# A change to a kernel

A Trainium2 kernel in raw Bass. Each change is traced through the code before it is run; then its result is given, and at the end why.

## The inputs

From the reference program:

~~~python
kernel_name = 'mk_adj_preln_d4_adj_r2_5cfa3b'
~~~

The reference program's inputs, by name, type and shape:

~~~text
x: float32 [8, 1024, 128]
adj: int32 [8, 1024, 1024]
L0_gnn_W: float32 [256, 128]
L0_gnn_b: float32 [128]
L1_gnn_W: float32 [128, 128]
L1_gnn_a: float32 [256, 1]
L2_gnn_W: float32 [128, 128]
L2_gnn_a: float32 [256, 1]
L3_gnn_Wq: float32 [128, 128]
L3_gnn_bq: float32 [128]
L3_gnn_Wk: float32 [128, 128]
L3_gnn_bk: float32 [128]
L3_gnn_Wv: float32 [128, 128]
L3_gnn_bv: float32 [128]
L3_gnn_Wo: float32 [128, 128]
L3_gnn_bo: float32 [128]
~~~

## The kernel

This version passes the check below. Parts that the changes do not touch are left out, as marked.

~~~python
import concourse.bass as bass
from concourse import mybir
from contextlib import ExitStack
F32 = mybir.dt.float32
BF16 = mybir.dt.bfloat16
FP8 = mybir.dt.float8e4
I32 = mybir.dt.int32
U32 = mybir.dt.uint32
ALU = mybir.AluOpType
ACT = mybir.ActivationFunctionType
AX = mybir.AxisListType.X
B, N, C = 8, 1024, 128
P = 128
T = N // P
HALF = N // 2
S = 25
ROUNDS = (S + 7) // 8
WB = 4
# ... lines 19 to 21 left out
PAIRS = T // 2
# ... lines 23 to 36 left out
ADD_TILES = ((0, 3), (3, 6), (6, 8))
# ... lines 38 to 42 left out
LOADS = 16
FOLDS = 5
PIECES = 2 * ROUNDS + 2
# ... lines 46 to 60 stand in the diff
    return not not_first(g)
class Chain:
    def __init__(self, count, g, n=0):
        self.sem, self.count, self.g, self.n = count.sem, count, g, n
    def next(self):
        self.n += 1
        assert self.n <= self.count.per
        return self.count.of(self.g, self.n)
def build(nc, x, adj, W0, b0, W1, a1, W2, a2, Wq, bq, Wk, bk, Wv, bv, Wo, bo, out):
    ctx = ExitStack()
    with ctx:
        def sb(name, shape, dt=F32):
# ... lines 73 to 80 stand in the diff
        onesb = sb("onesb", [P, P], BF16)
        wbase = sb("wbase", [P, NW])
        bitw = sb("bitw", [P, JW])
        wgt = sb("wgt", [P, JW], BF16)
        wbit = sb("wbit", [P, 2, WB], I32)
        identbig = sb("identbig", [P, P], BF16)
        ones3 = sb("ones3", [3, N], BF16)
        zrow = sb("zrow", [1, C])
        w0 = sb("w0", [P, 2, C])
        bcol = sb("bcol", [P, 2])
        bcol3 = sb("bcol3", [P, 2, 4], BF16)
        brow3 = sb("brow3", [3, 2, C], BF16)
# ... lines 93 to 101 left out
        hA = sb("hA", [P, T, C])
        hTA = sb("hTA", [P, N])
        adjk = sb("adjk", [P, 2, N], I32)
# ... lines 105 to 112 left out
        idx = sb("idx", [P, 2, T, S], U32)
        rows = sb("rows", [P, 2, S * C])
        agg = sb("agg", [P, 2, C])
        aggT = sb("aggT", [P, C])
        lnA = sb("lnA", [P, T, 12])
        xB = sb("xB", [P, T, C])
        outT = sb("outT", [P, 2, N])
# ... lines 120 to 126 left out
        ecol = sb("ecol", [P, T], BF16)
# ... lines 128 to 139 left out
        U1 = sb("U1", [P, T * N])
# ... lines 141 to 145 left out
        U2 = sb("U2", [P, 4 * N])
        Z = U2[:, 0:2 * N].rearrange("p (b n) -> p b n", b=2)
        NS = U2[:, 2 * N:3 * N]
        y = U2[:, 3 * N:4 * N]
        ye = U2[:, N:2 * N]
        qkr = U2[:, 2 * N:4 * N].rearrange("p (b n) -> p b n", b=2)
        PT3 = U2[:, :].rearrange("p (b h n) -> p b h n", b=2, h=2 * GH)
        att = U2[:, 0:N]
        attT = U2[:, N:2 * N]
        xo = U2[:, 3 * N:4 * N].rearrange("p (t c) -> p t c", t=T)
        parts = sb("parts", [P, 2, 3, N], BF16)
        junk_add = parts[:, 0, 0:2, :]
        junk_first = U2[:, 0:N].bitcast(BF16).rearrange("p (b n) -> p b n", b=2)
        vaug = sb("vaug", [P, T, H, VW])
# ... lines 160 to 165 stand in the diff
        def banks(b):
            return ps[:, b:b + 2, :].rearrange("p b n -> p (b n)")
        def bankb(b):
# ... lines 169 to 171 left out
        def mbank(jt):
            return (ABANK, OUTB)[jt % 2]
        ABANK = 7
        OUTB = 4
        MXB = 5
# ... lines 177 to 181 left out
        s_setact = sem("s_setact")
        s_zero = sem("s_zero")
        s_ready = sem("s_ready")
# ... lines 185 to 190 stand in the diff
        adjT_full = count("adjT_full", T)
        adjT_made = count("adjT_made", T)
        words_full = count("words_full", T)
        key_based = count("key_based", T)
        key_made = count("key_made", T)
# ... lines 196 to 210 stand in the diff
        mT_full = count("mT_full", T)
        mT_made = count("mT_made", T)
        erow_full = count("erow_full", 1)
        erow_ready = count("erow_ready", 1)
        ch_mb = count("ch_mb", 3)
# ... lines 216 to 276 left out
        def _(sp):
# ... lines 278 to 289 left out
            def load_x(g, par, done):
                if done is not None:
                    sp.wait_ge(abank_dve.sem, abank_dve.of(done, T))
                apart(sp)
                sp.dma_start(x0[:, par, :, :], x[g, :, :].rearrange("(t p) c -> p t c", p=P)).then_inc(x_loaded.sem, 16)
            def load_adj(g, t):
                if t >= 2:
                    sp.wait_ge(adjb_made.sem, adjb_made.of(g, t - 1))
# ... lines 298 to 304 stand in the diff
            def load_stacks(g):
                sp.wait_ge(pv_full.sem, pv_full.of(g, 2 * len(ADD_TILES)))
                apart(sp)
                for h in range(H):
                    sp.dma_start(stackk[KQ:KS, h, :], ones3[:, :]).then_inc(stacked[h].sem, 16)
                for h in range(H):
                    for n, (side, part) in enumerate(PART_ORDER):
                        if h == 0 and side == 1:
                            continue
                        if h == 0 and n < 4:
                            sp.wait_ge(qk_act.sem, qk_act.of(g, (2, 5, 6, 8)[n]))
                        elif h == 0:
                            sp.wait_ge(qk_dve.sem, qk_dve.of(g, (6, 8)[n - 4]))
                        elif h == 1 and n == 1:
                            sp.wait_ge(qk_act.sem, qk_act.of(g, 8))
                            sp.wait_ge(qk_dve.sem, qk_dve.of(g, 8))
                        for m, term in enumerate(TERMS):
                            if term[side] == part:
                                sp.dma_start((stackq, stackk)[side][m * D:(m + 1) * D, h, :],
                                             parts[h * D:(h + 1) * D, side, part, :]).then_inc(stacked[h].sem, 16)
            def store_last(g):
                sp.wait_ge(xo_ready.sem, xo_ready.before(g, 1))
                sp.dma_start(out[g - 1, :, :].rearrange("(t p) c -> p t c", p=P), xo).then_inc(o_stored.sem, 16)
            def store(g):
                sp.wait_ge(xo_ready.sem, xo_ready.of(g, 1))
                sp.dma_start(out[g, :, :].rearrange("(t p) c -> p t c", p=P), xo).then_inc(o_stored.sem, 16)
            def first(a, n):
                load_adj(a, 0)
                load_x(a, 0, None)
                load_adj(a, 1)
                for dst, src in loads:
                    sp.dma_start(dst, src).then_inc(s_wload, 16)
                sp.wait_ge(s_const, 1)
                for b in range(2):
                    sp.dma_start(hscr[b][N:N + 1, :], zrow[:, :]).then_inc(s_zero, 16)
                store_h(a, 0)
                load_adj(a, 2)
# ... lines 342 to 349 stand in the diff
                    load_x(n, par, g)
                    load_adj(n, 0)
                    load_adj(n, 1)
                if not_first(g):
                    store_last(g)
                if n is not None:
                    for t in range(2, T - 2):
                        load_adj(n, t)
                    store_h(n, par)
                load_stacks(g)
                if n is not None:
                    for t in range(T - 2, T):
                        load_adj(n, t)
            graphs(sp, first, both)
            store(B - 1)
            sp.wait_ge(o_stored.sem, 16 * B)
        @block.gpsimd
        def _(pool):
# ... lines 368 to 383 stand in the diff
                    apart(pool)
# ... lines 385 to 391 stand in the diff
                    gather(a, 1 - par)
            graphs(pool, lambda a, n: gather(a, 0), both)
        @block.vector
        def _(dve):
# ... lines 396 to 399 left out
            V.memset(ones3[:, :], 1.0)
            V.memset(bigb[:, :], BIG)
            V.memset(ps[:, OUTB, :], 0.0)
# ... lines 403 to 411 stand in the diff
            each = ident[:, :].rearrange("p (w b) -> p w b", b=WB)
            V.scalar_tensor_tensor(out=bitw[:, :], in0=each[:, :, 0], scalar=2.0, in1=each[:, :, 1], op0=ALU.mult,
# ... lines 414 to 421 left out
            def prepare_weights():
# ... lines 423 to 425 left out
                V.tensor_tensor(bcol[:, :], bcol[:, :], bcol3[:, :, 0], ALU.subtract).then_inc(ch_bias, 1)
# ... lines 427 to 435 left out
                V.tensor_copy(brow3[:, :, :], bankb(3)[0:3, 0:2 * C].rearrange("p (t n) -> p t n", t=2)).then_inc(bias_rows, 1)
# ... lines 437 to 454 left out
            def row_scales(ch, st):
# ... lines 456 to 465 left out
                V.tensor_scalar(r.bitcast(I32), w.bitcast(I32), -0.5, float(0x5f3759df), ALU.mult, ALU.add).then_inc(ch.sem, 1)
# ... lines 467 to 479 left out
            def stats_A(g, par):
                dve.wait_ge(x_loaded.sem, x_loaded.of(g, 16))
                if not_first(g):
                    dve.wait_ge(hA_ready.sem, hA_ready.before(g, 1))
# ... lines 484 to 486 left out
            def norm_rows_A(g, par):
                stats_A(g, par)
                scales_A(g)
# ... lines 490 to 523 left out
            def list_places(g, q):
                ch = Chain(list_steps, g, 2 * (q * TK + TOPS + 1))
                spread = lambda v: v.rearrange("p (w a) -> p w a", a=1).broadcast_to([P, 8 * ROUNDS, WB])
                along = lambda v: v.rearrange("p (a b) -> p a b", a=1).broadcast_to([P, 8 * ROUNDS, WB])
                bit, place = ([bits[:, u, n, :].rearrange("p (w b) -> p w b", b=WB) for u in range(2)] for n in range(2))
                for u in range(2):
                    dve.wait_ge(ch.sem, ch.next())
                    V.tensor_tensor(bit[u], spread(wint[:, u, 0, :]), along(wbit[:, 0, :]), ALU.bitwise_and).then_inc(ch.sem, 1)
                for u in range(2):
                    dve.wait_ge(ch.sem, ch.next())
                    V.tensor_tensor(place[u], spread(wint[:, u, 1, :]), along(wbit[:, 1, :]), ALU.subtract).then_inc(ch.sem, 1)
                for u in range(2):
                    dve.wait_ge(ch.sem, ch.next())
                    V.scalar_tensor_tensor(out=key2[:, u, :].rearrange("p (w b) -> p w b", b=WB), in0=bit[u], scalar=0.0,
                                           in1=place[u], op0=ALU.is_gt, op1=ALU.mult).then_inc(ch.sem, 1)
            def list_vals(g, q, r):
                eight_more(Chain(list_steps, g, 2 * (q * TK + TOPS + 4 + 2 * r)), vals, key2, r, None, 8 * WB * (r + 1))
            def list_idx(g, q, par):
                ch = Chain(list_steps, g, 2 * (q * TK + TK - 1))
                for u in range(2):
                    dve.wait_ge(ch.sem, ch.next())
                    V.tensor_scalar(idx[:, par, 2 * q + u, :], vals[:, u, 0:S], -1.0, float(N), ALU.mult,
                                    ALU.add).then_inc(idx_ready.sem, 1)
# ... lines 547 to 559 left out
            def fold_rows(g, t, part):
                ch = Chain(ch_fold, g, t * (FOLDS - 1) + (0, 1, 3)[part])
                r = rows[:, t % 2, :].rearrange("p (k c) -> p k c", k=S)
                if part == 0:
                    dve.wait_ge(gathered[t % 2].sem, gathered[t % 2].of(g, 16 * S * (t // 2 + 1)))
# ... lines 565 to 568 left out
                    dve.wait_ge(ch.sem, ch.next())
                    V.tensor_tensor(r[:, 0:3, :], r[:, 0:3, :], r[:, 3:6, :], ALU.max).then_inc(ch.sem, 1)
                else:
# ... lines 572 to 578 stand in the diff
                    V.tensor_tensor(agg[:, t % 2, :], r[:, 0, :], r[:, 1, :], ALU.max).then_inc(rows_used.sem, 1)
# ... lines 580 to 599 stand in the diff
                    dve.wait_ge(xo_ready.sem, xo_ready.before(g, 1))
                ch = Chain(ch_mb, g)
                dve.wait_ge(ch.sem, ch.next())
                V.tensor_scalar(nancol[:, :], ecol[:, :], HUGE, HUGE, ALU.mult, ALU.mult).then_inc(ch.sem, 1)
# ... lines 604 to 606 left out
            def norm_rows_B(g, l):
                if l == 0:
                    dve.wait_ge(abank_dve.sem, abank_dve.of(g, T))
# ... lines 610 to 627 left out
            def add_max(g, l):
# ... lines 629 to 648 left out
                V.tensor_tensor(c, s, m, ALU.subtract).then_inc(ch.sem, 1)
# ... lines 650 to 652 left out
                V.tensor_tensor(r, c, c3[:, :, 0], ALU.subtract).then_inc(ch.sem, 1)
# ... lines 654 to 656 left out
                V.tensor_tensor(c3[:, :, 2], r, c3[:, :, 1], ALU.subtract).then_inc(c_ready.sem, 1)
            def add_row(g, l):
                dve.wait_ge(c3_full.sem, c3_full.of(g, l + 1))
                V.tensor_copy(c3row[:, :], bankb(MXB)[0:3, :]).then_inc(c3row_ready.sem, 1)
            def add_logits(g, l, beside_tile):
                dve.wait_ge(ns_ready.sem, ns_ready.of(g, l + 1))
                for jt in range(T):
# ... lines 664 to 669 left out
                    V.scalar_tensor_tensor(out=Z[:, jt % 2, :], in0=NS, scalar=dcs[:, 0, jt:jt + 1],
                                           in1=banks(zbank(l, jt)), op0=ALU.max, op1=ALU.add).then_inc(z_ready.sem, 1)
                    beside_tile(jt)
            def add_out(g, l):
# ... lines 674 to 683 left out
                if l == 0:
# ... lines 685 to 693 left out
                    V.scalar_tensor_tensor(out=xB[:, :, :], in0=y.rearrange("p (t c) -> p t c", t=T), scalar=0.0,
                                           in1=xB[:, :, :], op0=ALU.max, op1=ALU.add).then_inc(ch.sem, 1)
                    dve.wait_ge(ch.sem, ch.next())
                    dve.wait_ge(ye_ready.sem, ye_ready.of(g, 1))
                    V.scalar_tensor_tensor(out=xB[:, :, :], in0=ye.rearrange("p (t c) -> p t c", t=T), scalar=1.0,
                                           in1=xB[:, :, :], op0=ALU.min, op1=ALU.add).then_inc(x_ready.sem, 1)
# ... lines 700 to 706 left out
            def qkv(g):
                def rest(side, n, after):
                    half = slice(n * HALF, (n + 1) * HALF)
                    dve.wait_ge(qk_act.sem, qk_act.of(g, after))
                    V.scalar_tensor_tensor(out=qkr[:, side, half], in0=ps[:, 2 - 2 * side + n, :], scalar=bqk[:, side:side + 1],
                                           in1=parts[:, side, 0, half], op0=ALU.add, op1=ALU.subtract).then_inc(qk_dve.sem, 1)
                def low(side, n, after):
                    half = slice(n * HALF, (n + 1) * HALF)
                    dve.wait_ge(qk_act.sem, qk_act.of(g, after))
                    V.tensor_tensor(parts[:, side, 2, half], qkr[:, side, half], parts[:, side, 1, half],
                                    ALU.subtract).then_inc(qk_dve.sem, 1)
# ... lines 718 to 731 left out
            def head_max(g, grp, middle):
# ... lines 733 to 759 left out
                V.scalar_tensor_tensor(out=r, in0=neg, scalar=-1.0, in1=m3[:, :, :, 0], op0=ALU.mult, op1=ALU.subtract).then_inc(ch.sem, 1)
# ... lines 761 to 763 left out
                V.tensor_tensor(m3[:, :, :, 2], r, m3[:, :, :, 1], ALU.subtract).then_inc(m_ready.sem, 1)
# ... lines 765 to 785 left out
            def stages(g, par, a, n):
# ... lines 787 to 865 left out
                ahead(reduce_rows, 0)
                ahead(make_key, 7, ABANK)
# ... lines 868 to 870 left out
                ahead(reduce_rows, 1)
                if a is None:
                    last_residual(y3_full.of(g, 1))
            def first(a, n):
                def pair(g, q, par):
# ... lines 876 to 891 stand in the diff
            graphs(dve, first, stages)
        @block.scalar
        def _(act):
            A = act
            def norm_A(g, par, t):
# ... lines 897 to 902 stand in the diff
                if t == T - 1:
                    op.then_inc(hA_ready.sem, 1)
            def apply_B(g, l, tiles):
                for t in tiles:
                    last = A.activation(xn[:, t, :], (xA if l == 0 else xB)[:, t, :], ACT.Identity,
                                        bias=lnB[:, t, 11:12], scale=lnB[:, t, 9:10])
# ... lines 909 to 919 left out
            def empties_row(g):
# ... lines 921 to 924 left out
                A.activation(erowb[:, :], bankb(ABANK)[0:1, :], ACT.Copy).then_inc(erow_ready.sem, 1)
            def adj_bits(g, t):
                act.wait_ge(adjk_loaded[t % 2].sem, adjk_loaded[t % 2].of(g, 16 * (t // 2 + 1)))
# ... lines 928 to 931 left out
                A.activation(adjb[:, :], adjk[:, t % 2, :], ACT.Copy).then_inc(adjb_made.sem, 1)
            def adj_T(g, t, bank):
# ... lines 934 to 938 left out
                A.activation(adjT[:, :], bankb(bank), ACT.Copy).then_inc(adjT_made.sem, 1)
            def evac_hA(g):
                for n in range(2):
                    act.wait_ge(hTA_full.sem, hTA_full.of(g, n + 1))
                    if n == 0:
                        if not_first(g):
                            act.wait_ge(l0_full.sem, l0_full.before(g, T))
                    A.activation(hTA[:, n * HALF:(n + 1) * HALF], ps[:, ABANK, :], ACT.Copy).then_inc(abank_act.sem, 1)
            def evac_agg(g, t):
                act.wait_ge(aggT_full.sem, aggT_full.of(g, t + 1))
                if t >= 1:
                    act.wait_ge(l0_full.sem, l0_full.of(g, t))
                A.activation(aggT[:, :], ps[:, ABANK, 0:P], ACT.Copy).then_inc(abank_act.sem, 1)
            def mask(g, t):
                if not_first(g):
                    act.wait_ge(mx_used.sem, mx_used.before(g, MXN - 2 * (T - 1 - t)))
                act.wait_ge(adjm_loaded[t % 2].sem, adjm_loaded[t % 2].of(g, 16 * (t // 2 + 1)))
                if t == 0 and not_first(g):
                    act.wait_ge(mT_full.sem, mT_full.before(g, T))
                A.activation(mb[:, t, :], adjm[:, t % 2, :], ACT.Copy, bias=-BIG, scale=BIG).then_inc(mb_made.sem, 1)
            def load_mask(g, t):
                if t >= 2:
                    act.wait_ge(mb_made.sem, mb_made.of(g, t - 1))
                elif not_first(g):
                    act.wait_ge(mb_made.sem, mb_made.before(g, T - 1 + t))
                apart(act)
                act.dma_start(adjm[:, t % 2, :], adj[g, t * P:(t + 1) * P, :]).then_inc(adjm_loaded[t % 2].sem, 16)
# ... lines 966 to 970 left out
            def take_x(g):
                act.wait_ge(abank_dve.sem, abank_dve.of(g, T))
                if not_first(g):
                    act.wait_ge(xo_ready.sem, xo_ready.before(g, 1))
                A.activation(xB[:, :, :], xA[:, :, :], ACT.Copy, bias=-1.0).then_inc(x_taken.sem, 1)
            def relu_T(g, l):
                if l == 0 and not_first(g):
                    act.wait_ge(otr_full.sem, otr_full.before(g, 2))
                for n in range(2):
                    act.wait_ge(hT_full.sem, hT_full.of(g, 2 * l + n + 1))
                    A.activation(hT[:, n * HALF:(n + 1) * HALF], ps[:, (0 if l else 2) + n, :], ACT.Relu).then_inc(hT_ready.sem, 1)
# ... lines 982 to 988 left out
            def add_rows_evac(g, l):
                act.wait_ge(ns_full.sem, ns_full.of(g, l + 1))
                A.activation(NS, banks(0 if l else 2), ACT.Copy).then_inc(ns_ready.sem, 1)
                if l == 1:
                    act.wait_ge(cs_full.sem, cs_full.of(g, 1))
                    A.activation(colsum[:, :], ps[0:1, OUTB, CS:CS + AW], ACT.Copy).then_inc(cs_ready.sem, 1)
            def add_exp(g, l, beside_tile):
                for jt in range(T):
# ... lines 997 to 999 left out
                    A.activation(PT[:, jt, :], Z[:, jt % 2, :], ACT.Exp, **kw).then_inc(pt_ready.sem, 1)
                    beside_tile(jt)
            def add_elu(g):
                act.wait_ge(ch_y.sem, ch_y.of(g, 2))
                A.activation(ye, y, ACT.Exp).then_inc(ye_ready.sem, 1)
            def qk_evac(g):
# ... lines 1006 to 1010 left out
                def mid(side, n, after):
                    half = slice(n * HALF, (n + 1) * HALF)
                    act.wait_ge(qk_dve.sem, qk_dve.of(g, after))
                    A.activation(parts[:, side, 1, half], qkr[:, side, half], ACT.Copy).then_inc(qk_act.sem, 1)
# ... lines 1015 to 1037 left out
            def out_copy(g, grp):
                act.wait_ge(pv3_done.sem, pv3_done.of(g, (grp + 1) * T))
                A.activation(sums3[:, grp, :], ps[:, OUTB, :], ACT.Copy).then_inc(out_evac.sem, 1)
# ... lines 1041 to 1052 left out
            def att_evac(g):
                act.wait_ge(attT_full.sem, attT_full.of(g, 1))
                A.activation(attT, banks(MXB), ACT.Copy).then_inc(attT_ready.sem, 1)
            def stages(g, par, a, n):
# ... lines 1057 to 1136 left out
                def masks(half):
                    if half == 0:
                        ahead(adj_bits, 7)
                    if half == 6:
                        ahead(adj_T, 7, ABANK)
                    if half == 14:
                        beside(empties_row)
                    if half in (1, 3, 5, 7, 9):
                        beside(mask, (half - 1) // 2 + 3)
                    if half in (0, 2, 4, 6):
                        beside(load_mask, half // 2 + 4)
                exps(g, 3, masks)
# ... lines 1149 to 1152 left out
                att_evac(g)
                beside(relu_T, 0)
            def first(a, n):
# ... lines 1156 to 1181 stand in the diff
                apply_first(a, 1)
            graphs(act, first, stages)
        @block.tensor
        def _(pe):
            M = pe.matmul
# ... lines 1187 to 1191 left out
            def words(g, t, bank):
                pe.wait_ge(adjT_made.sem, adjT_made.of(g, t + 1))
                for jt in range(T):
# ... lines 1195 to 1206 stand in the diff
                    pe.wait_ge(key_made.sem, key_made.of(g, t))
                pe.wait_ge(abank_dve.sem, abank_dve.of(a, done))
                word_T(g, t, ABANK)
            pe.wait_ge(s_setdve, 2)
            early_words(0, 0)
            early_words(0, 1)
            pe.wait_ge(s_wload, 16 * LOADS)
            pe.wait_ge(s_setdve, 3)
            for n in range(4):
                pe.transpose(ps[:, 0, n * P:(n + 1) * P], wnat[:, n, :], ident[:, :])
            for n in range(2):
                pe.transpose(bankb(3)[0:3, n * P:(n + 1) * P], bcol3[:, n, 0:3], identb[:, :])
            for l in range(2):
                last = pe.transpose(ps[:, 1, l * P:(l + 1) * P], wadd[l][:, 0:C], ident[:, :])
            last.then_inc(s_setpe, 1)
            pe.wait_ge(s_setdve, 4)
            for l in range(2):
                last = M(ps[:, 2, 2 * l:2 * l + 2], wtmp[:, l, :], aadd[l][:, :], start=True, stop=True)
# ... lines 1225 to 1230 stand in the diff
                    if n == 0:
                        if not_first(g):
                            pe.wait_ge(mT_made.sem, mT_made.before(g, T - 1))
                    else:
                        pe.wait_ge(abank_act.sem, abank_act.of(g, 1))
                    for t in range(4 * n, 4 * n + 4):
                        last = pe.transpose(ps[:, ABANK, (t % 4) * P:(t % 4 + 1) * P], hA[:, t, :], ident[:, :])
                    last.then_inc(hTA_full.sem, 1)
            def agg_T(g, t, lists_of=None, keys=0):
                if lists_of is not None:
                    pe.wait_ge(key_made.sem, key_made.of(lists_of, keys))
                pe.wait_ge(rows_used.sem, rows_used.of(g, t + 1))
                if t == 0:
                    pe.wait_ge(abank_act.sem, abank_act.of(g, 2))
                else:
                    pe.wait_ge(abank_dve.sem, abank_dve.of(g, t))
                pe.transpose(ps[:, ABANK, 0:P], agg[:, t % 2, :], ident[:, :]).then_inc(aggT_full.sem, 1)
            def agg_out(g, t):
                pe.wait_ge(abank_act.sem, abank_act.of(g, 3 + t))
                o = ps[:, ABANK, P:2 * P]
# ... lines 1251 to 1259 stand in the diff
                pe.wait_ge(ch_mb.sem, ch_mb.of(g, 1))
                pe.wait_ge(abank_dve.sem, abank_dve.of(g, T))
                for t in range(T):
                    last = pe.transpose(bankb(ABANK)[0:1, t * P:(t + 1) * P], ecol[:, t:t + 1], identb[:, :])
# ... lines 1264 to 1334 left out
            def add_attend(g, l, beside_tile):
                def bank(jt, n):
                    return ps[:, zbank(l, jt) + n, :]
                def masks(jt):
                    for n in range(2):
                        M(bank(jt, n), identbig[:, :], mT[:, jt, n * HALF:(n + 1) * HALF], start=True, stop=False)
# ... lines 1341 to 1349 left out
                def empty_sums(n):
                    t0, t1 = ADD_TILES[n]
# ... lines 1352 to 1501 left out
            def stages(g, par, a, n):
# ... lines 1503 to 1574 left out
                def turns(slot):
                    if slot == 8:
                        ahead(word_T_beside, 7, a, T)
                    if slot == 20:
                        ahead(words, 7, ABANK)
                    if slot == 36:
# ... lines 1581 to 1584 left out
                beside(mask_T, 1)
                beside(add_rows, 0)
                beside(mask_T, 2)
# ... lines 1588 to 1601 stand in the diff
_INS = ['x', 'adj', 'L0_gnn_W', 'L0_gnn_b', 'L1_gnn_W', 'L1_gnn_a', 'L2_gnn_W', 'L2_gnn_a', 'L3_gnn_Wq', 'L3_gnn_bq',
        'L3_gnn_Wk', 'L3_gnn_bk', 'L3_gnn_Wv', 'L3_gnn_bv', 'L3_gnn_Wo', 'L3_gnn_bo']
def kernel(**inputs):
# ... lines 1605 to 1616 left out
~~~

## The check

Each version is built for the chip and then run in the instruction-level simulator with its race detector on. The run must end, and the outputs must be finite and agree with the reference within bounds. A version can fail by a data race, a semaphore race, a deadlock, NaN or inf, wrong values, a read of memory that it has not written, or a refusal by the build. The simulator fills memory that was never written with NaN and refuses most reads of bytes that still belong to an earlier tile. The race detector takes semaphore waits and drains, with what follows from them, as order. Queue order serves between TensorE's matmuls and transposes, except in the row-tile case below; on another engine it does not order a compute instruction's write after an earlier compute instruction's read, whatever the distance. It also counts as data races, when nothing orders them, two engines on one PSUM bank and 32-partition quadrant, reads included; two matmuls from different row tiles of one tiling mode into one bank and quadrant; and two Pool instructions in which different Q7 cores both read or both write the same 16 partitions, the cores being counted from each operand's start partition. A wait on an engine's compute instruction covers its earlier compute instructions. Most reads of SBUF or PSUM bytes last written under another tensor's name are refused, padding included.

## Change 1, to the kernel above

~~~diff
--- before.py
+++ after.py
@@ -46,15 +46,21 @@
 JW = P // WB
 CH_C = 1 + 6
 LN_STEPS = 4 + 3 * NEWTON + 1
+PICKED = 3
+PICKED_SLOT = {0: 1, 1: 3, 2: 5}
+FIRST_TILES = (3, 0, 4, 1, 5, 2, 6, 7)
+QUADS = (S + 3) // 4
+CHUNKS = (S + 7) // 8
+F16 = mybir.dt.float16
 def apart(eng):
     eng.nop(nofuse=True)
 class Count:
-    def __init__(self, sem, per):
-        self.sem, self.per = sem, per
+    def __init__(self, sem, per, skip=0):
+        self.sem, self.per, self.skip = sem, per, skip
     def of(self, g, n):
-        return g * self.per + n
+        return g * self.per + (n - self.skip)
     def before(self, g, n):
-        return g * self.per + (n - self.per)
+        return g * self.per + (n - self.per - self.skip)
 def not_first(g):
     return not isinstance(g, int) or g > 0
 def is_first(g):
@@ -73,8 +79,8 @@
             return ctx.enter_context(nc.sbuf_tensor(name, shape, dt))
         def sem(name):
             return ctx.enter_context(nc.semaphore(name))
-        def count(name, per):
-            return Count(sem(name), per)
+        def count(name, per, skip=0):
+            return Count(sem(name), per, skip)
         ident = sb("ident", [P, P])
         identb = sb("identb", [P, P], BF16)
         ones = sb("ones", [P, P])
@@ -160,6 +166,16 @@
         mxp = sb("mxp", [P, 2, GH, T])
         mneg = sb("mneg", [P, 3, GH, T])
         m3 = sb("m3", [P, GH, T, 4], BF16)
+        onehot = U1[:, :].bitcast(BF16).rearrange("p (b t n) -> p b t n", b=2, t=T)
+        diag = U2[:, 0:S * P // 2].bitcast(F16)
+        spread = U2[:, S * P // 2:S * P].bitcast(F16)
+        hp = parts[:, 0, :, :]
+        hrest = xB[:, :, :]
+        acc = outT[:, 0, :]
+        onesh = outT[:, 1, 0:P // 2].bitcast(F16)
+        jcol = outT[:, 1, P // 2:P // 2 + T]
+        idxf = outT[:, 1, P:P + PICKED * S].rearrange("p (s k) -> p s k", s=PICKED)
+        accT = outT[:, 1, 2 * P:(2 + PICKED) * P].rearrange("p (s c) -> p s c", s=PICKED)
         rdh = sb("rdh", [P, NG, T // 2, 2 * GH])
         ps = ctx.enter_context(nc.psum_tensor("ps", [P, 8, HALF], F32))
         hscr = [nc.dram_tensor(f"hscr{n}", (N + 1, C), F32).ap() for n in range(2)]
@@ -185,6 +201,17 @@
         ch_bitw = sem("ch_bitw")
         ch_bias = sem("ch_bias")
         bias_rows = sem("bias_rows")
+        hp_act = sem("hp_act")
+        hp_dve = sem("hp_dve")
+        idxf_made = sem("idxf_made")
+        diag_made = sem("diag_made")
+        spread_full = sem("spread_full")
+        spread_made = sem("spread_made")
+        hot_made = sem("hot_made")
+        picked_full = sem("picked_full")
+        picked_used = sem("picked_used")
+        acc_step = sem("acc_step")
+        acc_done = sem("acc_done")
         x_loaded = count("x_loaded", 16)
         adjk_loaded = [count("adjk0", 16 * T // 2), count("adjk1", 16 * T // 2)]
         adjb_made = count("adjb_made", T)
@@ -196,15 +223,16 @@
         hA_ready = count("hA_ready", 1)
         h_stored = count("h_stored", 16)
         hTA_full = count("hTA_full", 2)
-        abank_act = count("abank_act", 2 + T)
+        abank_act = count("abank_act", 2 + T, PICKED)
         abank_dve = count("abank_dve", T)
         idx_ready = count("idx_ready", T)
-        gathered = [count("gath0", 16 * S * T // 2), count("gath1", 16 * S * T // 2)]
-        rows_used = count("rows_used", T)
-        aggT_full = count("aggT_full", T)
+        gathered = [count("gath0", 16 * S * T // 2, 16 * S * ((PICKED + 1) // 2)),
+                    count("gath1", 16 * S * T // 2, 16 * S * (PICKED // 2))]
+        rows_used = count("rows_used", T, PICKED)
+        aggT_full = count("aggT_full", T, PICKED)
         l0_full = count("l0_full", T)
         ch_lnA = count("ch_lnA", LN_STEPS)
-        ch_fold = count("ch_fold", T * (FOLDS - 1))
+        ch_fold = count("ch_fold", T * (FOLDS - 1), PICKED * (FOLDS - 1))
         list_steps = count("list_steps", T * TK)
         adjm_loaded = [count("adjm0", 16 * T // 2), count("adjm1", 16 * T // 2)]
         mb_made = count("mb_made", T)
@@ -298,7 +326,8 @@
                 elif not_first(g):
                     sp.wait_ge(adjb_made.sem, adjb_made.before(g, T - 1 + t))
                 apart(sp)
-                sp.dma_start(adjk[:, t % 2, :], adj[g, t * P:(t + 1) * P, :]).then_inc(adjk_loaded[t % 2].sem, 16)
+                rt = FIRST_TILES[t] if is_first(g) else t
+                sp.dma_start(adjk[:, t % 2, :], adj[g, rt * P:(rt + 1) * P, :]).then_inc(adjk_loaded[t % 2].sem, 16)
             def store_h(g, par):
                 sp.wait_ge(hA_ready.sem, hA_ready.of(g, 1))
                 sp.dma_start(hscr[par][0:N, :].rearrange("(t p) c -> p t c", p=P), hA[:, :, :]).then_inc(h_stored.sem, 16)
@@ -342,8 +371,10 @@
                 load_x(n, 1, None)
                 for t in range(3, T):
                     load_adj(a, t)
+                load_adj(n, 0)
+                load_adj(n, 1)
                 store_h(n, 1)
-                for t in range(T):
+                for t in range(2, T):
                     load_adj(n, t)
             def both(g, par, a, n):
                 if n is not None:
@@ -368,16 +399,19 @@
             pool.memset(ident[:, :], 0.0).then_inc(s_ready, 1)
             pool.memset(zrow[:, :], 0.0).then_inc(s_const, 1)
             pool.iota(wbase[:, :].bitcast(I32), pattern=[[-2 ** WB, NW]], base=2 ** WB * NW, channel_multiplier=0).then_inc(s_ready, 1)
-            pool.wait_ge(s_ready, 2)
+            pool.iota(jcol.bitcast(I32), pattern=[[P, T]], base=0, channel_multiplier=1).then_inc(s_ready, 1)
+            pool.wait_ge(s_ready, 3)
             pool.affine_select(out=ident[:, :], in_=ident[:, :], compare_op=ALU.not_equal, fill=1.0,
                                base=0, pattern=[[-1, P]], channel_multiplier=1).then_inc(s_ready, 1)
             pool.wait_ge(s_zero, 32)
             def gather(g, par):
-                for t in range(T):
-                    pool.wait_ge(idx_ready.sem, idx_ready.of(g, t + 1))
-                    if t == 0:
+                t0 = PICKED if is_first(g) else 0
+                for t in range(t0, T):
+                    slot = FIRST_TILES.index(t) if is_first(g) else t
+                    pool.wait_ge(idx_ready.sem, idx_ready.of(g, slot + 1))
+                    if t == t0:
                         pool.wait_ge(h_stored.sem, h_stored.of(g, 16))
-                    if t >= 2:
+                    if t >= t0 + 2:
                         pool.wait_ge(rows_used.sem, rows_used.of(g, t - 1))
                     elif not_first(g):
                         pool.wait_ge(rows_used.sem, rows_used.before(g, T - 1 + t))
@@ -385,7 +419,7 @@
                     for k in range(S):
                         pool.indirect_dma_start(
                             out=rows[:, t % 2, k * C:(k + 1) * C], out_offset=None, in_=hscr[par][:, :],
-                            in_offset=bass.IndirectOffsetOnAxis(ap=idx[:, par, t, k:k + 1], axis=0),
+                            in_offset=bass.IndirectOffsetOnAxis(ap=idx[:, par, slot, k:k + 1], axis=0),
                         ).then_inc(gathered[t % 2].sem, 16)
             def both(g, par, a, n):
                 if a is not None:
@@ -403,9 +437,11 @@
             for b in range(WB):
                 V.memset(wbit[:, 0, b:b + 1], 1 << (WB - 1 - b))
                 V.memset(wbit[:, 1, b:b + 1], b)
+            V.memset(onesh, 1.0)
             V.memset(onesb[:, :], 1.0).then_inc(s_setdve, 1)
             dve.wait_ge(s_setdve, 1)
-            dve.wait_ge(s_ready, 3)
+            dve.wait_ge(s_ready, 4)
+            V.tensor_copy(jcol, jcol.bitcast(I32))
             V.tensor_copy(identb[:, :], ident[:, :])
             V.tensor_scalar(identbig[:, :], ident[:, :], BIG, None, ALU.mult)
             V.tensor_copy(wbase[:, :], wbase[:, :].bitcast(I32))
@@ -572,7 +608,7 @@
                     dve.wait_ge(ch.sem, ch.count.of(g, ch.n))
                     V.tensor_tensor(r[:, 0:2, :], r[:, 0:2, :], r[:, 2:S:S - 3, :], ALU.max).then_inc(ch.sem, 1)
                     dve.wait_ge(ch.sem, ch.next())
-                    if t >= 2:
+                    if t >= (PICKED + 2 if is_first(g) else 2):
                         dve.wait_ge(aggT_full.sem, aggT_full.of(g, t - 1))
                     elif not_first(g):
                         dve.wait_ge(aggT_full.sem, aggT_full.before(g, T - 1 + t))
@@ -580,20 +616,21 @@
             def reduce_rows(g, t):
                 for part in range(3):
                     fold_rows(g, t, part)
-            def finish_rows(g, t, par):
-                dve.wait_ge(l0_full.sem, l0_full.of(g, t + 1))
+            def finish_rows(g, t, par, place=None):
+                dve.wait_ge(l0_full.sem, l0_full.of(g, (t if place is None else place) + 1))
                 if t == 0 and not_first(g):
                     dve.wait_ge(x_taken.sem, x_taken.before(g, 1))
                 V.scalar_tensor_tensor(out=xA[:, t, :], in0=ps[:, ABANK, P:2 * P], scalar=0.0, in1=x0[:, par, t, :],
                                        op0=ALU.max, op1=ALU.add).then_inc(abank_dve.sem, 1)
-            def reduce_step(g, t, par):
-                reduce_rows(g, t)
-                if t >= 1:
-                    finish_rows(g, t - 1, par)
             def mark_empties(g, par):
                 if not_first(g):
                     dve.wait_ge(erow_full.sem, erow_full.before(g, 1))
                 dve.wait_ge(idx_ready.sem, idx_ready.of(g, T))
+                if is_first(g):
+                    for t0, t1, slots in ((0, 3, slice(1, 6, 2)), (3, 6, slice(0, 6, 2))):
+                        V.tensor_scalar(ecol[:, t0:t1], idx[:, par, slots, 0], float(N), None, ALU.is_equal)
+                    V.tensor_scalar(ecol[:, 6:T], idx[:, par, 6:T, 0], float(N), None, ALU.is_equal).then_inc(ch_mb.sem, 1)
+                    return
                 V.tensor_scalar(ecol[:, :], idx[:, par, :, 0], float(N), None, ALU.is_equal).then_inc(ch_mb.sem, 1)
             def empties_nan(g):
                 if not_first(g):
@@ -876,16 +913,75 @@
                     for u in range(2):
                         make_key(g, 2 * q + u, MXB + u)
                     lists(g, q, par)
+                def rest_of_h():
+                    dve.wait_ge(hp_act, 1)
+                    V.tensor_tensor(hrest, hA[:, :, :], hp[:, 0, :].rearrange("p (t c) -> p t c", t=T), ALU.subtract).then_inc(hp_dve, 1)
+                def low_of_h():
+                    dve.wait_ge(hp_act, 2)
+                    V.tensor_tensor(hp[:, 2, :].rearrange("p (t c) -> p t c", t=T), hrest,
+                                    hp[:, 1, :].rearrange("p (t c) -> p t c", t=T), ALU.subtract).then_inc(hp_dve, 1)
+                def compare(q):
+                    if q >= CHUNKS * PICKED:
+                        return
+                    sl, c = divmod(q, CHUNKS)
+                    w = min(8, S - 8 * c) * P
+                    dve.wait_ge(spread_made, sl * QUADS + min(2 * c + 2, QUADS))
+                    if q >= 2:
+                        dve.wait_ge(picked_full, q - 1)
+                    for jt in range(T):
+                        V.tensor_scalar(onehot[:, q % 2, jt, 0:w], spread[:, 8 * c * P:8 * c * P + w], jcol[:, jt:jt + 1], None,
+                                        ALU.is_equal).then_inc(hot_made, 1)
+                def take_max(q):
+                    sl, c = divmod(q, CHUNKS)
+                    w = min(8, S - 8 * c) * P
+                    got = banks(2 * (q % 2))[:, 0:w]
+                    n = sl * (CHUNKS + 2) + c
+                    dve.wait_ge(picked_full, q + 1)
+                    if c == 0:
+                        V.tensor_scalar(acc, got, 0.0, None, ALU.max).then_inc(picked_used, 1)
+                        return
+                    dve.wait_ge(picked_used, q)
+                    V.tensor_tensor(acc[:, 0:w], acc[:, 0:w], got, ALU.max).then_inc(picked_used, 1)
+                    if c == CHUNKS - 1:
+                        dve.wait_ge(picked_used, q + 1)
+                        V.tensor_tensor(acc[:, 0:4 * P], acc[:, 0:4 * P], acc[:, 4 * P:8 * P], ALU.max).then_inc(acc_step, 1)
+                        dve.wait_ge(acc_step, 2 * sl + 1)
+                        V.tensor_tensor(acc[:, 0:2 * P], acc[:, 0:2 * P], acc[:, 2 * P:4 * P], ALU.max).then_inc(acc_step, 1)
+                        dve.wait_ge(acc_step, 2 * sl + 2)
+                        V.tensor_tensor(accT[:, sl, :], acc[:, 0:P], acc[:, P:2 * P], ALU.max).then_inc(acc_done, 1)
                 norm_rows_A(a, 0)
                 pair(a, 0, 0)
+                rest_of_h()
                 prepare_weights()
-                for q in range(1, PAIRS):
-                    pair(a, q, 0)
-                norm_rows_A(n, 1)
-                for t in range(T):
-                    reduce_step(a, t, 0)
-                    if t % 2 == 0:
-                        pair(n, t // 2, 1)
+                low_of_h()
+                compare(0)
+                compare(1)
+                for sl in range(PICKED):
+                    q = CHUNKS * sl
+                    pair(a, sl + 1, 0)
+                    take_max(q)
+                    compare(q + 2)
+                    take_max(q + 1)
+                    compare(q + 3)
+                    if sl == 0:
+                        norm_rows_A(n, 1)
+                    else:
+                        finish_rows(a, PICKED + sl - 1, 0, 2 * sl - 2)
+                        finish_rows(a, sl - 1, 0, 2 * sl - 1)
+                    take_max(q + 2)
+                    compare(q + 4)
+                    take_max(q + 3)
+                    compare(q + 5)
+                    reduce_rows(a, PICKED + sl)
+                finish_rows(a, 2 * PICKED - 1, 0, 2 * PICKED - 2)
+                finish_rows(a, PICKED - 1, 0, 2 * PICKED - 1)
+                pair(n, 0, 1)
+                pair(n, 1, 1)
+                reduce_rows(a, 2 * PICKED)
+                finish_rows(a, 2 * PICKED, 0)
+                pair(n, 2, 1)
+                pair(n, 3, 1)
+                reduce_rows(a, T - 1)
                 finish_rows(a, T - 1, 0)
                 mark_empties(a, 0)
                 norm_rows_B(a, 0)
@@ -897,6 +993,7 @@
                 if t == 0:
                     act.wait_ge(ch_lnA.sem, ch_lnA.of(g, LN_STEPS))
                     if not_first(g):
+                        act.wait_ge(hp_dve, 1)
                         act.wait_ge(h_stored.sem, h_stored.before(g, 16))
                         act.wait_ge(hTA_full.sem, hTA_full.before(g, 2))
                 op = A.activation(hA[:, t, :], x0[:, par, t, :], ACT.Relu, bias=lnA[:, t, 11:12], scale=lnA[:, t, 9:10])
@@ -1156,26 +1253,69 @@
                 def tile(g, t):
                     adj_bits(g, t)
                     adj_T(g, t, MXB + t % 2)
+                def diagonals(sl):
+                    act.wait_ge(idx_ready.sem, idx_ready.of(a, PICKED_SLOT[sl] + 1))
+                    A.activation(idxf[:, sl, :], idx[:, 0, PICKED_SLOT[sl], :].bitcast(I32), ACT.Copy).then_inc(idxf_made, 1)
+                    act.wait_ge(idxf_made, sl + 1)
+                    if sl >= 1:
+                        act.wait_ge(spread_full, sl * QUADS)
+                    for k in range(S):
+                        op = A.activation(diag[:, k * P:(k + 1) * P], ident[:, :], ACT.Copy, scale=idxf[:, sl, k:k + 1])
+                        if k % 4 == 3 or k == S - 1:
+                            op.then_inc(diag_made, 1)
+                def spread_out(sl):
+                    for v in range(QUADS):
+                        w = min(4, S - 4 * v) * P
+                        act.wait_ge(spread_full, sl * QUADS + v + 1)
+                        if sl >= 1:
+                            act.wait_ge(hot_made, T * ((sl - 1) * CHUNKS + v // 2 + 1))
+                        A.activation(spread[:, 4 * v * P:4 * v * P + w], ps[:, OUTB, 0:w], ACT.Copy).then_inc(spread_made, 1)
+                def evac_first(t, place):
+                    act.wait_ge(aggT_full.sem, aggT_full.of(a, t + 1))
+                    if place >= 1:
+                        act.wait_ge(l0_full.sem, l0_full.of(a, place))
+                    A.activation(aggT[:, :], ps[:, ABANK, 0:P], ACT.Copy).then_inc(abank_act.sem, 1)
+                def masks(t0, t1):
+                    for t in range(t0, t1):
+                        mask(a, t)
+                        if t + 2 < T:
+                            load_mask(a, t + 2)
                 load_mask(a, 0)
                 load_mask(a, 1)
                 tile(a, 0)
                 tile(a, 1)
                 for t in range(T):
                     norm_A(a, 0, t)
-                for t in range(2, T):
-                    tile(a, t)
+                act.wait_ge(hA_ready.sem, hA_ready.of(a, 1))
+                A.activation(hp[:, 0, :].rearrange("p (t c) -> p t c", t=T), hA[:, :, :], ACT.Copy).then_inc(hp_act, 1)
+                diagonals(0)
+                act.wait_ge(hp_dve, 1)
+                A.activation(hp[:, 1, :].rearrange("p (t c) -> p t c", t=T), hrest, ACT.Copy).then_inc(hp_act, 1)
+                spread_out(0)
+                tile(a, 2)
+                tile(a, 3)
                 evac_hA(a)
-                for t in range(T):
-                    mask(a, t)
-                    if t + 2 < T:
-                        load_mask(a, t + 2)
-                for t in range(T):
-                    norm_A(n, 1, t)
-                for t in range(T):
-                    evac_agg(a, t)
-                    if t % 2 == 0:
-                        tile(n, t)
-                        tile(n, t + 1)
+                for sl in range(PICKED):
+                    g, t = (a, 2 * sl + 4) if sl < PICKED - 1 else (n, 0)
+                    tile(g, t)
+                    if sl < PICKED - 1:
+                        diagonals(sl + 1)
+                    tile(g, t + 1)
+                    if sl < PICKED - 1:
+                        spread_out(sl + 1)
+                    if sl == 0:
+                        for t in range(T):
+                            norm_A(n, 1, t)
+                    masks(3 * sl, min(3 * sl + 3, T))
+                    evac_first(PICKED + sl, 2 * sl)
+                tile(n, 2)
+                tile(n, 3)
+                tile(n, 4)
+                evac_first(2 * PICKED, 2 * PICKED)
+                tile(n, 5)
+                tile(n, 6)
+                tile(n, 7)
+                evac_first(T - 1, T - 1)
                 empties_row(a)
                 mask_T(a, 0)
                 apply_first(a, 0)
@@ -1195,12 +1335,14 @@
                     last = M(ps[:, bank, jt * JW:(jt + 1) * JW], adjT[:, jt * P:(jt + 1) * P], wgt[:, :],
                              start=True, stop=True)
                 last.then_inc(words_full.sem, 1)
-            def early_words(g, t):
+            def early_word_T(g, t):
                 if t >= 2:
                     pe.wait_ge(key_made.sem, key_made.of(g, t - 1))
                 elif not_first(g):
                     pe.wait_ge(key_made.sem, key_made.before(g, T - 1 + t))
                 word_T(g, t, MXB + t % 2)
+            def early_words(g, t):
+                early_word_T(g, t)
                 words(g, t, MXB + t % 2)
             def word_T_beside(g, t, a, done):
                 if t >= 1:
@@ -1225,6 +1367,49 @@
             last.then_inc(s_setpe, 1)
             pe.wait_ge(s_setdve, 6)
             pe.wait_ge(bias_rows, 1)
+            def spread_in(sl, v):
+                w = min(4, S - 4 * v) * P
+                pe.wait_ge(diag_made, sl * QUADS + v + 1)
+                if sl + v > 0:
+                    pe.wait_ge(spread_made, sl * QUADS + v)
+                M(ps[:, OUTB, 0:w], onesh, diag[:, 4 * v * P:4 * v * P + w], start=True, stop=True).then_inc(spread_full, 1)
+            def pick(q, beside_eight):
+                sl, c = divmod(q, CHUNKS)
+                k = min(8, S - 8 * c)
+                if q == 0:
+                    pe.wait_ge(hp_dve, 2)
+                if q >= 2:
+                    pe.wait_ge(picked_used, q - 1)
+                for b in range((k + 3) // 4):
+                    w = min(4, k - 4 * b) * P
+                    for jt in range(T):
+                        if b == 0:
+                            pe.wait_ge(hot_made, T * q + jt + 1)
+                        for m in range(3):
+                            last = M(ps[:, 2 * (q % 2) + b, 0:w], hp[:, m, jt * C:(jt + 1) * C],
+                                     onehot[:, q % 2, jt, 4 * b * P:4 * b * P + w], start=(jt + m == 0), stop=(jt == T - 1 and m == 2))
+                        if jt % 3 == 2:
+                            beside_eight(3 * b + jt // 3)
+                    if b == (k + 3) // 4 - 1:
+                        last.then_inc(picked_full, 1)
+                    beside_eight(3 * b + 2)
+            def first_out(g, t, place, sl=None):
+                if sl is not None:
+                    pe.wait_ge(acc_done, sl + 1)
+                    pe.wait_ge(abank_dve.sem, abank_dve.of(g, place))
+                else:
+                    pe.wait_ge(abank_act.sem, abank_act.of(g, 3 + t))
+                o = ps[:, ABANK, P:2 * P]
+                M(o, hTA[:, t * P:(t + 1) * P], w0[:, 0, :], start=True, stop=False)
+                M(o, aggT[:, :] if sl is None else accT[:, sl, :], w0[:, 1, :], start=False, stop=False)
+                M(o, ones3[:, 0:P], brow3[:, 0, :], start=False, stop=True).then_inc(l0_full.sem, 1)
+            def first_T(g, t, place):
+                pe.wait_ge(rows_used.sem, rows_used.of(g, t + 1))
+                if place == 0:
+                    pe.wait_ge(abank_act.sem, abank_act.of(g, 2 + PICKED))
+                else:
+                    pe.wait_ge(abank_dve.sem, abank_dve.of(g, place))
+                pe.transpose(ps[:, ABANK, 0:P], agg[:, t % 2, :], ident[:, :]).then_inc(aggT_full.sem, 1)
             def trans_hA(g):
                 pe.wait_ge(hA_ready.sem, hA_ready.of(g, 1))
                 for n in range(2):
@@ -1251,9 +1436,6 @@
                 M(o, hTA[:, t * P:(t + 1) * P], w0[:, 0, :], start=True, stop=False)
                 M(o, aggT[:, :], w0[:, 1, :], start=False, stop=False)
                 M(o, ones3[:, 0:P], brow3[:, 0, :], start=False, stop=True).then_inc(l0_full.sem, 1)
-            def agg_tile(g, t):
-                agg_T(g, t)
-                agg_out(g, t)
             def erow_T(g, lists_of):
                 if lists_of is not None:
                     pe.wait_ge(key_made.sem, key_made.of(lists_of, T))
@@ -1588,14 +1770,49 @@
                 beside(mask_T, 3)
                 out_project(g)
             def first(a, n):
-                for t in range(2, T):
-                    early_words(a, t)
+                for v in range(QUADS):
+                    spread_in(0, v)
+                early_words(a, 2)
+                early_words(a, 3)
                 trans_hA(a)
-                for t in range(T):
-                    agg_tile(a, t)
-                    if t % 2 == 0:
-                        early_words(n, t)
-                        early_words(n, t + 1)
+                for sl in range(PICKED):
+                    g, t = (a, 2 * sl + 4) if sl < PICKED - 1 else (n, 0)
+                    q = CHUNKS * sl
+                    def outs(i):
+                        if sl >= 1 and i == 0:
+                            first_out(a, PICKED + sl - 1, 2 * sl - 2)
+                        if i == 3:
+                            early_word_T(g, t)
+                        if sl >= 1 and i == 5:
+                            first_out(a, sl - 1, 2 * sl - 1, sl - 1)
+                    def lists_of(i):
+                        if i == 0:
+                            words(g, t, MXB + t % 2)
+                            early_word_T(g, t + 1)
+                        if i == 5:
+                            words(g, t + 1, MXB + (t + 1) % 2)
+                    def spreads(i):
+                        if sl < PICKED - 1:
+                            spread_in(sl + 1, i)
+                    pick(q, outs)
+                    pick(q + 1, lists_of)
+                    pick(q + 2, spreads)
+                    if sl < PICKED - 1:
+                        spread_in(sl + 1, QUADS - 1)
+                    pick(q + 3, lambda i: None)
+                    first_T(a, PICKED + sl, 2 * sl)
+                first_out(a, 2 * PICKED - 1, 2 * PICKED - 2)
+                first_out(a, PICKED - 1, 2 * PICKED - 1, PICKED - 1)
+                early_words(n, 2)
+                early_words(n, 3)
+                early_words(n, 4)
+                first_T(a, 2 * PICKED, 2 * PICKED)
+                first_out(a, 2 * PICKED, 2 * PICKED)
+                early_words(n, 5)
+                early_words(n, 6)
+                early_words(n, 7)
+                first_T(a, T - 1, T - 1)
+                first_out(a, T - 1, T - 1)
                 erow_T(a, None)
                 mask_T(a, 0)
             graphs(pe, first, stages)
~~~

### Trace

1. Inventory, in diff order.
   - Constants: PICKED=3, QUADS=7, CHUNKS=4, and the FIRST_TILES and PICKED_SLOT maps.
   - `Count` gets `skip`. It is applied to abank_act, gathered, rows_used, aggT_full and ch_fold.
   - Aliases: onehot in U1; diag and spread in U2; hp in parts; hrest in xB; acc, onesh, jcol, idxf and accT in outT.
   - Eleven new semaphores.
   - SP: adjacency tiles of graph 0 are loaded in permuted order, and two loads of n come before `store_h(n, 1)`.
   - Pool: one iota more, s_ready now reaches 4, and the gather starts at tile 3.
   - DVE: onesh and jcol set-up, fold guard, finish_rows place, mark_empties slots, compare, take_max, new order.
   - ACT: norm_A guard, diagonals, spread_out, evac_first, masks.
   - PE: spread_in, pick, first_out, first_T, new order. Banks 0 to 3, OUTB=4, MXB 5 and 6, ABANK=7.

2. Sizes of the aliases. U2 holds 4096 fp32 per partition; diag takes 0..1600 and spread 1600..3200, each 3200 fp16, which is S*P. onehot needs 2*8*1024=16384 bf16, and U1 has 8192 fp32, exactly that. In outT[:, 1]: onesh 0..64, jcol 64..72, idxf 128..203, accT 256..640. They are disjoint.

3. Do the index tricks compute the gather? diag[j, k*128+j] = idx[j, k]; the ones matmul spreads it over all partitions. Indices reach 1024, exact in fp16. The comparison with jcol = i + 128*jt gives one-hot columns, and hp (three bf16 pieces of h) times onehot accumulates h[idx] transposed. Index 1024 matches nothing and gives 0, as the zero row does. The chunk widths are 1024, 1024, 1024, 128. acc is set by `V.tensor_scalar(acc, got, 0.0, None, ALU.max)`, and h is a ReLU output, so 0 is harmless. The values hold.

4. Slots. FIRST_TILES = (3,0,4,1,5,2,6,7), so tiles 0, 1, 2 sit in slots 1, 3, 5, equal to PICKED_SLOT. mark_empties takes slots 1,3,5 for tiles 0..2 and 0,2,4 for 3..5. That agrees.

5. jcol and s_ready. Pool increments at memset, wbase iota, jcol iota and affine_select, total 4; DVE waits for 4. onesh is written before the s_setdve increment that PE awaits before spread_in. compare reads jcol after spread_made, which follows ACT, then PE, then the s_setdve waits that follow set-up. Ordered.

6. ACT diagonals: idxf is written, `idxf_made` is awaited at sl+1, then it is read as scale. For sl=1, diag is rewritten after `spread_full` >= 7, the last read of the first round. spread_out at sl=1, v=0 waits hot_made >= 8*1 (chunk 0 compared); v=2 waits 16; v=6 waits 32. These match v//2+1 chunks. spread_in waits spread_made sl*7+v before rewriting bank 4. Closed.

7. pick and compare use two halves. compare(q) from q=2 waits picked_full >= q-1, and pick(q) waits picked_used >= q-1, so banks 2*(q%2) and the next one are free. take_max(0) increments picked_used to 1; pick(2) needs 1. q=11 is the last chunk; compare(12) and later return. Closed.

8. Skipped counters, last and first trips.
   - rows_used: tile 3 waits of(0,4)=1. Graph 1 tile 0 needs before(1,7)=8+7-8-3=4, which is tile 6, the last user of parity 0.
   - gathered[1]: tile 3 waits 800-400=400. gathered[0]: tile 4 waits 1200-800=400. One tile is 25*16=400.
   - aggT_full: tile 5's guard is of(0,4)=1. ch_fold for tile 3 starts at 12-12=0.
   These fit five gathered tiles in graph 0.

9. abank_act is different: per is 10, skip is 3, but the two evac_hA increments come before the skipped tiles. Every reader is listed:
   - first_T at place 0: of(0, 2+PICKED) = 5-3 = 2, both evacuations. Right.
   - first_out(3): of(0,6)=3. Right; first_out(7): of(0,10)=7. Right.
   - Graph 1, trans_hA: of(1,1)=10+1-3=8; graph 0 gives 2+5=7, so 8 is the first evacuation. Right.
   - Graph 0, trans_hA: unchanged `pe.wait_ge(abank_act.sem, abank_act.of(g, 1))` gives 0*10 + (1-3) = -2.
   The threshold should stand for 1. At -2 it holds nothing back.

10. Does anything else order that place? The PE code of trans_hA for n=0 transposes hA tiles 0..3 into `ps[:, ABANK, ...]`, all 512 columns, and increments hTA_full. For n=1 the only wait is the one just computed; the transposes of tiles 4..7 go to the same columns of bank 7. ACT in evac_hA waits `hTA_full.of(g, 1)` = 1 and reads `ps[:, ABANK, :]` into hTA. The PE write for n=1 therefore has no order after the ACT read for n=0. The hA_ready wait stands before the loop and the first graph has no mT_made wait, so no transitive path leads from ACT's read back to PE. Before the change of(0,1) was 1 and closed this. The same bank and all four quadrants are touched, which the Trainium skill's PSUM page also names as a collision between two engines.

11. Could the call be absent, or g not be 0? `first(a, n)` of PE calls `trans_hA(a)` directly after `early_words(a, 3)`, and ACT's first calls `evac_hA(a)`. a is the first graph, as the skip arithmetic and `is_first(g)` assume. The hazard is on every run. Should the negative immediate be refused by the builder, the failure would be earlier; no printed line says so.

12. Remaining places. PE's order in round 0 is pick(0) with early_word_T(a,4) at i=3, then words, then spreads; ACT supplies tile(a,4), diagonals(1), tile(a,5), spread_out(1). DVE's pair(a,1) needs words 2 and 3, issued before pick(0), and its idx_ready feeds diagonals(1). No cycle appears. bank 7 in later rounds: first_T(place) waits abank_dve.of(place), and first_out with sl waits it too. norm_A of n waits hp_dve 1, so hrest's read of hA is over; hp_act's read of hA is ordered on ACT through hp_dve.

13. Weighing. The arithmetic, layout and handshakes of the new path hold, but the skip on abank_act empties graph 0's wait between the two halves of trans_hA. The forecast is an unordered PE write against an ACT read in PSUM bank 7; a refusal of the negative threshold is the lesser possibility.

Verdict before the run: it fails with a data race (chance of passing: 5 in 100).

### Result

The version was refused by the build.

~~~text
ValueError: I-18439: sem-ge-imm wait on semaphore #133 (abank_act) compares with -2, which the hardware reads as unsigned 4294967294. A wait value must be between 0 and 2147483647.
  line 1833, in kernel: return run_bass_kernel_spmd(nc, [arrays], core_ids=[0]).results[0]["out_x"]
~~~

## Trying a fix

Steps 9 and 10 found this fault: the unchanged wait in `trans_hA` takes `abank_act.of(g, 1)`, which `skip` = 3 turns into the refused -2 in graph 0. Both `evac_hA` increments precede the skipped tiles, so graph 0 must wait for 1; later graphs keep the shifted count.

~~~diff
--- before.py
+++ after.py
@@ -1418,5 +1418,5 @@
                             pe.wait_ge(mT_made.sem, mT_made.before(g, T - 1))
                     else:
-                        pe.wait_ge(abank_act.sem, abank_act.of(g, 1))
+                        pe.wait_ge(abank_act.sem, 1 if is_first(g) else abank_act.of(g, 1))
                     for t in range(4 * n, 4 * n + 4):
                         last = pe.transpose(ps[:, ABANK, (t % 4) * P:(t % 4 + 1) * P], hA[:, t, :], ident[:, :])
~~~

Graph 0 now waits for the first `evac_hA` increment, so the second group of transposes follows ACT's read of bank 7; graph 1 still waits for 8. ACT reaches that increment without needing the second group, so no cycle arises. The other printed counts are positive where they are used. The build refusal hid the whole run, so a race over the aliases in `U2`, `xB`, `parts` or `outT`, whose other users are partly left out, remains possible. Chance of passing: 80 in 100.

The patched version deadlocked.

~~~text
DeadlockException: Deadlock detected!
simulate(): machine quiescent with 15 timeline(s) still parked — deadlock:
  Core 0: PE waits for DVE, DVE waits for PE.
  The program has branches, so an instruction said to be still to come may never run.
  Core 0: PE is stuck at I-18781 (Matmult, kernel.py:1403): abank_dve (Sem134) is 0 and must be >= 1. DVE I-5242 (TensorScalarPtr, kernel.py:623) would add 1, but comes 11 instructions after I-5229, where DVE is stuck; 47 more instructions would add to it.
  Core 0: DVE is stuck at I-5229 (EventSemaphore, just before kernel.py:944): picked_full (Sem117) is 5 and must be >= 6. PE I-18859 (Matmult, kernel.py:1389) would add 1, but comes 68 instructions after I-18781, where PE is stuck; 6 more instructions would add to it.
[cut]
~~~

### A second try, on top of the first

The build refusal is gone; it hid a cycle that step 12 missed. PE waits for `abank_dve` >= 1: that is `first_out(a, sl - 1, 2 * sl - 1, sl - 1)` at sl = 1, place 1, called by `outs(5)` at the end of `pick(4)`. DVE waits in `take_max(5)` for `picked_full` >= 6, which `pick(5)` supplies, and that follows PE's stalled call. The missing increment is `finish_rows` of tile 3, place 0, which the change puts after `take_max(q + 1)` and `compare(q + 3)`. Its own input, `first_out` of tile 3, was already issued at `outs(0)`. The repair must run that `finish_rows` before `take_max(q + 1)`. Moving PE's call into `pick(q + 1)` would also do; the DVE move leaves PE's schedule whole. The same cycle at sl = 2, place 3, is closed by the same lines.

~~~diff
--- before.py
+++ after.py
@@ -962,4 +962,6 @@
                     take_max(q)
                     compare(q + 2)
+                    if sl >= 1:
+                        finish_rows(a, PICKED + sl - 1, 0, 2 * sl - 2)
                     take_max(q + 1)
                     compare(q + 3)
@@ -967,5 +969,4 @@
                         norm_rows_A(n, 1)
                     else:
-                        finish_rows(a, PICKED + sl - 1, 0, 2 * sl - 2)
                         finish_rows(a, sl - 1, 0, 2 * sl - 1)
                     take_max(q + 2)
~~~

At sl = 1 DVE now needs only `l0_full` = 1 before raising `abank_dve` to 1, so PE leaves `pick(4)` and `pick(5)` supplies `picked_full` = 6. At sl = 2 the counts are 3 and 3. Place 0 still precedes place 1, and `acc` is untouched by the moved call. The later rounds and the tail, walked by the printed counts, show no further cycle. A race over aliased buffers used in left-out lines is the remaining risk. Chance of passing: 77 in 100.

The patched version passed the check.

The run confirms both repairs together; neither was shown free of races alone, and the version was not run on a chip. The patch cures both faults. The second forecast's "needs only `l0_full` = 1" is too narrow: `take_max(4)` and `compare(6)` still stand in front, with their own waits. Its "must" is too strong, as its own alternative shows. That alternative is itself stated too widely: the call must stand at slot 5 of `pick(q + 1)`, after the matmul that raises `picked_full`. At an earlier slot of `pick(5)`, PE would still stop before it supplies `picked_full` = 6 (not run). Given up: in rounds 1 and 2, `take_max(q + 1)` can no longer start before this `finish_rows`.

## Why change 1 failed

The rule of the first fault is the builder's, stated in its message: a wait value lies between 0 and 2147483647. Before the change `skip` did not exist, so `of(0, 1)` gave 1. A threshold merely clamped to 0 would have satisfied the builder and left PE's second group unordered after ACT's read (not run).

The second fault follows another rule: each engine runs its queue in order, so a wait can be met only if the instruction that supplies it does not stand behind a wait that depends on it. PE and DVE each kept the supplier behind the stalled wait. Nothing protected these lines before: the old `first` had no `pick`, `take_max` or `first_out`. It ran `agg_tile` on PE and `reduce_step` on DVE in one common tile order.

On a chip. The build refuses this version, so no program exists and nothing reaches a chip.

The trace in hindsight. The verdict that the version fails held, but the forecast of a data race was wrong. Step 9 found the line and the value, then said "it holds nothing back", assuming a signed comparison that nothing printed before the run supports. Step 10's conclusion that PE's second write is unordered rests on the same assumption: read as unsigned 4294967294, the threshold would hold PE back, not let it through. Step 9 also says that every reader is listed, but it leaves out graph 1's `agg_T` and `agg_out`; their values, 9 and 10 + t, are right. Step 11 raised a refusal yet said that the hazard is on every run, though a refused build has no run, and step 13 still ranked the refusal below the race.

Step 12's "No cycle appears" is false: it follows PE's order in round 0 only, and the first try's run showed a cycle in round `sl` = 1. Step 13's statement that the handshakes of the new path hold is false for the same reason. The first try missed it too: its forecast looked for a cycle only around the patched wait, and named a race as the remaining risk. The patched version does not have the cycle, because the `finish_rows` of the even place now precedes `take_max(q + 1)`.

To carry over. When a count helper gains an offset for increments skipped in the first graph, evaluate every caller there, above all those placed before the skip, and treat a negative threshold as a build refusal. When work is interleaved by callbacks, trace a later round too, where the `sl >= 1` branches first run.
